# A change to a kernel

A Trainium2 kernel in raw Bass. Each change is traced through the code before it is run; then its result is given, and at the end why.

## The inputs

From the reference program:

~~~python
kernel_name = 'mk_conv_seq_d2_conv_nchw512_80eca2'
~~~

The reference program's inputs, by name, type and shape:

~~~text
x: float32 [8, 512, 32, 32]
L0_conv_Wq: float32 [512, 512]
L0_conv_bq: float32 [512]
L0_conv_Wk: float32 [512, 512]
L0_conv_bk: float32 [512]
L0_conv_Wv: float32 [512, 512]
L0_conv_bv: float32 [512]
L0_conv_Wo: float32 [512, 512]
L0_conv_bo: float32 [512]
L0_conv_gamma: float32 [512]
L0_conv_beta: float32 [512]
L1_conv_gamma: float32 [512]
L1_conv_beta: float32 [512]
L1_conv_w_qkv: float32 [1536, 512]
L1_conv_b_qkv: float32 [1536]
L1_conv_w_proj: float32 [512, 512]
L1_conv_b_proj: float32 [512]
~~~

## The kernel

This version passes the check below. Parts that the changes do not touch are left out, as marked.

~~~python
from contextlib import ExitStack
import numpy as np
import concourse.bass as bass
from concourse import mybir
F32 = mybir.dt.float32
F32R = mybir.dt.float32r
BF16 = mybir.dt.bfloat16
ALU = mybir.AluOpType
ACT = mybir.ActivationFunctionType
AX_X = mybir.AxisListType.X
B, C, N = 8, 512, 1024
P = 128
HEADS = 8
D = C // HEADS
CT = C // P
NT = N // P
HALF = 512
NH = N // HALF
# ... lines 19 to 24 stand in the diff
class Arena:
    def __init__(self, tensor, size):
        self.tensor, self.size, self.at = tensor, size, 0
    def take(self, *shape):
        n = int(np.prod(shape))
        assert self.at + n <= self.size, (self.at, n, self.size)
        view = self.tensor[:, self.at:self.at + n]
        self.at += n
        if len(shape) > 1:
            names = "abcdef"[:len(shape)]
            view = view.rearrange(f"p ({' '.join(names)}) -> p {' '.join(names)}",
                                  **dict(zip(names[1:], shape[1:])))
        return view
def f(ap):
    return ap.bitcast(F32)
def build(nc, x, wq_t, wv_t, wk, wo_t, bq0, bv0, bk0, bo0, gamma0, beta0, gamma1, beta1, w1, bqkv1, bproj1, out):
    y_dram = nc.dram_tensor("y_dram", [B, C, N], F32).ap()
    w1_dram = nc.dram_tensor("w1_dram", [GRAN, P, 2, CT, P], F32R).ap()
    x_v = x.rearrange("b (j p) n -> b p j n", p=P)
    y_v = y_dram.rearrange("b (j p) n -> b p j n", p=P)
# ... lines 45 to 49 left out
    with ExitStack() as ctx:
        def sb(name, shape, dt):
            return ctx.enter_context(nc.sbuf_tensor(name, shape, dt))
        def sem(name):
            return ctx.enter_context(nc.semaphore(name))
        R_SIZE, A_SIZE = 152 * 256, 50 * 256
        r_all = sb("r_all", [P, R_SIZE], F32R)
        a_all = sb("a_all", [P, A_SIZE], F32)
# ... lines 58 to 70 stand in the diff
        stats = a0.take(CT, B * NH, 6)
        group_avg = a0.take(P)
        w32 = y32.rearrange("p a j n -> p a (j n)").rearrange("p a (j m) -> p a j m", j=CT)
# ... lines 74 to 76 left out
        xn = r1.take(2, CT, N)
        q_a = r1.take(2, 2, N)
        k_a = r1.take(2, 2, N)
        k_b = r1.take(2, 2, N)
        q_b = r1.take(2, N)
        hid = r1.take(2, CT, N)
        v_t = a1.take(NT, C)
# ... lines 84 to 93 stand in the diff
        ones64 = s.take(D)
        max2 = s.take(2, NT, NH)
        max_cols = s.take(4, 32)
# ... lines 97 to 100 left out
        gn_in = s.take(CT, B)
        gn_mean = s.take(CT, B)
        x1_mean = s.take(CT, B)
# ... lines 104 to 113 stand in the diff
            return psum[i // 2][:, i % 2, :]
        w_loaded = [sem("w_loaded0"), sem("w_loaded1")]
        consts_loaded = sem("consts_loaded")
        x_loaded = [sem(f"x_loaded{h}") for h in range(NH)]
        y_stored = [sem(f"y_stored{h}") for h in range(NH)]
        w_hi_done = sem("w_hi_done")
        w_lo_done = sem("w_lo_done")
        consts_ready = sem("consts_ready")
        dve_step = sem("dve_step")
        pool_step = sem("pool_step")
        x_hi_done = sem("x_hi_done")
        x_lo_done = sem("x_lo_done")
        ring_full = sem("ring_full")
# ... lines 127 to 133 stand in the diff
        c_ready = sem("c_ready")
        y_full = sem("y_full")
        y_ready = sem("y_ready")
# ... lines 137 to 142 left out
        gn_averaged = sem("gn_averaged")
        norm_ready = sem("norm_ready")
        var_ready = sem("var_ready")
# ... lines 146 to 151 stand in the diff
        xn_lo_done = sem("xn_lo_done")
        work_full = sem("work_full")
        work_free = sem("work_free")
# ... lines 155 to 164 left out
        hid_hi_done = sem("hid_hi_done")
        hid_lo_done = sem("hid_lo_done")
        res_loaded = sem("res_loaded")
# ... lines 168 to 175 stand in the diff
        QK, SMAX, SUMS = 2 * NH, 2 * NT * NH, NH
        WORK0 = QK + SMAX + 1 + NT
        WORK = PAIRS * (QK + SMAX + 1 + SUMS) + NT + CT * NH
# ... lines 179 to 182 left out
        def sums_used(b, p, last):
            if p == 0:
                return b * WORK + (WORK0 - CT * NH - (NT - 5))
            return b * WORK + (WORK0 + p * (NEXT + SUMS) + (0 if last and p == PAIRS - 1 else QK // 2))
        def proj_used(b, t, last):
# ... lines 188 to 194 left out
        ONE = 1
        class Tally:
# ... lines 197 to 200 left out
            def next(self):
                self.n += 1
                return self.base + self.n, bank(6 + self.n % 2)
            def upto(self, n=0):
# ... lines 205 to 215 stand in the diff
                sp.dma_start(to, of).then_inc(consts_loaded, 16)
            for to, of in ((bo_c, bo0), (bk_c, bk0), (g0_c, gamma0), (b0_c, beta0), (g1_c, gamma1), (b1_c, beta1),
                           (bp_c, bproj1), (bqkv_c, bqkv1)):
                with nc.allow_non_contiguous_dma(reason="a bias column, 2 KB in all"):
                    sp.dma_start(to, column(of)).then_inc(consts_loaded, 16)
# ... lines 221 to 241 stand in the diff
            def load_stream(slot, first):
                sp.dma_start(f(w_s[:, slot].rearrange("p g a j m -> p g (a j m)")), pieces(first, 2)).then_inc(ws_loaded[slot], 16)
            def load_y(b, us_):
                for u in us_:
                    if u >= 2:
                        sp.wait_ge(xn_lo_done, b * NH * CT + u - 1)
# ... lines 248 to 256 stand in the diff
                sp.wait_ge(work_full, qk_used(b, 0))
                load_stream(0, 6)
                sp.wait_ge(work_full, qk_used(b, 1))
                load_stream(1, 10 if last else 0)
                if not last:
                    load_y(b + 1, range(2))
                if not last:
                    load_y(b + 1, range(2, NH * CT))
                sp.wait_ge(work_full, qk_used(b, 2))
                load_stream(0, 8)
                if not last:
                    sp.wait_ge(work_full, qk_used(b, 3))
                    load_stream(1, 10)
                sp.wait_ge(pv_done, ONE + (b + 1) * PAIRS * NT)
                sp.wait_ge(sum_step, ONE + (b + 1) * PAIRS * 2 * (NT - 1))
                sp.dma_start(res32, y_v[b]).then_inc(res_loaded, 16)
                for o in range(CT):
                    sp.wait_ge(work_free, proj_used(b, (o + 1) * NH, last))
# ... lines 275 to 283 left out
        def _(pool):
# ... lines 285 to 323 left out
            for h in range(2):
                pad = slice(D - h * D, 2 * D - h * D)
                pick = slice(D - h * D, D - h * D + NT)
                for to, value in ((q_b[pad, h], 0.0), (k_b[pad, 0, h], 0.0), (k_b[pad, 1, h], 0.0),
# ... lines 328 to 330 left out
                    pool.memset(f(to), value).then_inc(pads_ready, 1)
                    n += 1
            def batch1(b, last):
                for p in range(PAIRS):
                    for i in range(1, NT):
                        for h in range(2):
                            if i == 1 and h == 0:
                                pool.wait_ge(work_full, sums_used(b, p, last))
                            pool.wait_ge(probs_ready, ONE + b * PAIRS * 2 * NT + p * 2 * NT + 2 * i + h + 1)
                            pool.wait_ge(sum_step, ONE + b * PAIRS * 2 * (NT - 1) + p * 2 * (NT - 1) + 2 * (i - 1) + h)
                            pool.tensor_tensor(p_sum[:, h], probs[:, 0, h] if i == 1 else p_sum[:, h],
                                               probs[:, i % 2, h], ALU.add).then_inc(sum_step, 1)
            with pool.Fori(0, B - 1) as b:
                batch1(b, False)
# ... lines 345 to 379 stand in the diff
                    act.wait_ge(y_counted, b * NH * CT)
# ... lines 381 to 394 stand in the diff
                of_k, cols = i // 2, slice(i % 2 * HALF, (i % 2 + 1) * HALF)
                bias = bqkv_c[:, of_k * CT + pair:of_k * CT + pair + 1]
                to = (q_a, k_a)[of_k]
                for h in range(2):
                    rows_ = slice(h * D, h * D + D)
                    act.activation(to[rows_, par, h, cols], ps[rows_, :], ACT.Identity, bias=bias[rows_]).then_inc(qk_hi_done, 1)
                if of_k:
                    act.wait_ge(qk_hi_done, 2 * (count + i + 1))
                    for h in range(2):
                        rows_, others = slice(h * D, h * D + D), slice(D - h * D, 2 * D - h * D)
                        act.activation(k_a[others, par, h, cols], f(k_a[rows_, par, h, cols]), ACT.Copy).then_inc(k_twice, 1)
            def q_b_hi(par):
                for h in range(2):
                    rows_ = slice(h * D, h * D + D)
                    act.activation(q_b[rows_, h], f(q_a[rows_, par, h]), ACT.Copy).then_inc(q_b_ready, 1)
            def hid_hi(b, pair, h):
                cols = slice(h * HALF, (h + 1) * HALF)
                act.wait_ge(o_normed, ONE + b * PAIRS * NH + pair * NH + h + 1)
                act.activation(hid[:, HI, pair, cols], o32[:, cols], ACT.Identity,
                               bias=bqkv_c[:, 2 * CT + pair:2 * CT + pair + 1]).then_inc(hid_hi_done, 1)
            for i, (v, root) in enumerate(((bn_var, bn_scale), (gn_in, gn_tmp))):
                act.wait_ge(var_ready, i + 1)
                act.activation(root, v, ACT.Sqrt).then_inc(root_ready, 1)
            act.sem_inc(probs_ready, ONE)
# ... lines 419 to 425 stand in the diff
            def batch1(b, last):
                work.start(b)
                for p in range(PAIRS):
                    more = p < PAIRS - 1 or not last
# ... lines 430 to 434 left out
                    for i in range(NT):
                        for h in range(2):
                            act.wait_ge(scores_full, pairs * 2 * NT + 2 * i + h + 1)
                            if h == 0 and i >= 2:
                                act.wait_ge(pv_done, ONE + pairs * NT + i - 1)
                            if i >= 2:
                                act.wait_ge(sum_step, ONE + pairs * 2 * (NT - 1) + 2 * (max(i - 2, 1) - 1) + h + 1)
# ... lines 442 to 475 left out
                    act.wait_ge(hid_lo_done, ONE + pairs * NH)
                    act.wait_ge(pv_done, ONE + (pairs + 1) * NT)
                    act.activation(o32, psum[2][:, :, :].rearrange("p a n -> p (a n)"), ACT.Copy).then_inc(o_ready, 1)
# ... lines 479 to 483 left out
                                   bias=res_bias[:, o:o + 1]).then_inc(res_scaled, 1)
            with act.Fori(0, B - 1) as b:
                batch1(b, False)
# ... lines 487 to 523 stand in the diff
                        dve.wait_ge(m_split, b * 2 * CT)
                    for e in range(2):
                        part = slice(e * D, e * D + D)
                        of = bank(g)[part, g % 2 * P + e * D:g % 2 * P + e * D + D]
                        dve.tensor_copy(ms[part, HI, g, part], of).then_inc(dve_step, 1)
                    dve.wait_ge(dve_step, b * STEPS + FIRST + 2 * g + 2)
                    for e in range(2):
                        part = slice(e * D, e * D + D)
                        of = bank(g)[part, g % 2 * P + e * D:g % 2 * P + e * D + D]
# ... lines 533 to 568 stand in the diff
                steps += 1
                ins.then_inc(dve_step, 1)
                dve.wait_ge(dve_step, steps)
            def invert(root, v, tmp):
                then(dve.reciprocal(root, root))
                then(dve.tensor_tensor(tmp, root, root, ALU.mult))
                then(dve.tensor_tensor(tmp, tmp, v, ALU.mult))
                then(dve.tensor_scalar(tmp, tmp, -0.5, 1.5, ALU.mult, ALU.add))
                then(dve.tensor_tensor(root, root, tmp, ALU.mult))
# ... lines 578 to 580 left out
            for j in range(CT):
                dve.bn_aggr(bn_mv[:, j], stats[:, j].rearrange("p a k -> p (a k)")).then_inc(dve_step, 1)
                for b in range(B):
                    dve.bn_aggr(mean_var[:, j, b], stats[:, j, b * NH:(b + 1) * NH].rearrange("p a k -> p (a k)")).then_inc(dve_step, 1)
            steps += CT * (B + 1)
            dve.wait_ge(dve_step, steps)
# ... lines 587 to 594 left out
            dve.tensor_tensor(x1_mean, x1_mean, wide(bn_bias), ALU.add).then_inc(gn_moved, 1)
# ... lines 596 to 600 left out
            then(dve.tensor_tensor(gn_in, mean_var[:, :, :, 1], wide(bn_scale), ALU.mult))
            then(dve.tensor_tensor(gn_in, gn_in, wide(bn_scale), ALU.mult))
            dve.tensor_tensor(gn_in, gn_in, gn_tmp, ALU.add).then_inc(gn_moved, 1)
            dve.wait_ge(gn_averaged, 2)
            dve.tensor_scalar(gn_in, bank(7)[:, 0:CT * B].rearrange("p (j b) -> p j b", b=B), EPS, None, ALU.add).then_inc(var_ready, 1)
            dve.wait_ge(root_ready, 2)
            invert(gn_tmp, gn_in, root_tmp.rearrange("p (j b) -> p j b", b=B))
            then(dve.tensor_tensor(gn_tmp, gn_tmp, wide(g1_c), ALU.mult))
            then(dve.tensor_tensor(xn_scale, gn_tmp, wide(bn_scale), ALU.mult))
            then(dve.tensor_tensor(xn_bias, wide(bn_bias), gn_mean, ALU.subtract))
            then(dve.tensor_tensor(xn_bias, xn_bias, gn_tmp, ALU.mult))
            then(dve.memset(max_cols, 0.0))
# ... lines 613 to 619 stand in the diff
                j, cols = u // NH, slice(u % NH * HALF, (u % NH + 1) * HALF)
                dve.wait_ge(xn_hi_done, b * NH * CT + u + 1)
                dve.tensor_tensor(xn[:, LO, j, cols], y_half[:, u % 2], f(xn[:, HI, j, cols]), ALU.subtract).then_inc(xn_lo_done, 1)
            def qk_lo(pair, par, i, count):
                n, ps = work.next()
                dve.wait_ge(qk_hi_done, 2 * (count + i + 1))
                of_k, cols = i // 2, slice(i % 2 * HALF, (i % 2 + 1) * HALF)
                bias = bqkv_c[:, of_k * CT + pair:of_k * CT + pair + 1]
                for h in range(2):
                    rows_, others = slice(h * D, h * D + D), slice(D - h * D, 2 * D - h * D)
                    to = k_b[rows_, par, h, cols] if of_k else q_a[others, par, h, cols]
                    ins = dve.scalar_tensor_tensor(out=to, in0=ps[rows_, :], scalar=bias[rows_],
# ... lines 632 to 634 left out
            def max_tile(t):
                n, ps = work.next()
                h, tile, half = t // (NT * NH), t // NH % NT, t % NH
# ... lines 638 to 642 left out
            def max_rows(pairs):
# ... lines 644 to 646 left out
                for h in range(2):
                    of = ps[32 * h:32 * h + NT, 0:P].unsqueeze(1).to_broadcast([NT, NT, P])
                    to = q_b[D - h * D:D - h * D + NT, h].rearrange("p (j t) -> p j t", j=NT)
                    ins = dve.tensor_tensor(to, of, mask[32 * h:32 * h + NT, :, :], ALU.mult)
                ins.then_inc(work_free, 1)
            def v_tile(b, i):
# ... lines 653 to 656 left out
                dve.tensor_copy(v_t[:, i], ps).then_inc(work_free, 1)
            def normalise(b, pair, h):
                n, ps = work.next()
                cols, halves = slice(h * HALF, (h + 1) * HALF), b * PAIRS * NH + pair * NH + h
                dve.wait_ge(work_full, n)
                dve.wait_ge(o_normed, ONE + halves)
                dve.reciprocal(recip, ps).then_inc(work_free, 1)
                if h == 0:
                    dve.wait_ge(o_ready, ONE + b * PAIRS + pair + 1)
                dve.wait_ge(work_free, n)
                dve.tensor_tensor(o32[:, cols], o32[:, cols], recip, ALU.mult).then_inc(o_normed, 1)
            def hid_lo(b, pair, h):
                cols = slice(h * HALF, (h + 1) * HALF)
                dve.wait_ge(hid_hi_done, b * PAIRS * NH + pair * NH + h + 1)
                dve.scalar_tensor_tensor(out=hid[:, LO, pair, cols], in0=o32[:, cols],
                                         scalar=bqkv_c[:, 2 * CT + pair:2 * CT + pair + 1],
                                         in1=f(hid[:, HI, pair, cols]), op0=ALU.add, op1=ALU.subtract).then_inc(hid_lo_done, 1)
            dve.sem_inc(hid_lo_done, ONE)
# ... lines 675 to 685 stand in the diff
                max_tile(t)
            max_join()
# ... lines 688 to 690 left out
            def batch1(b, last):
                work.start(b)
                for p in range(PAIRS):
                    more = p < PAIRS - 1 or not last
# ... lines 695 to 733 left out
                for t in range(CT * NH):
                    n, ps = work.next()
                    o, cols = t // NH, slice(t % NH * HALF, (t % NH + 1) * HALF)
                    dve.wait_ge(work_full, n)
                    dve.wait_ge(res_scaled, b * CT + o + 1)
                    dve.tensor_tensor(res32[:, o, cols], ps, res32[:, o, cols], ALU.add).then_inc(work_free, 1)
            with dve.Fori(0, B - 1) as b:
# ... lines 741 to 743 left out
        def _(pe):
            def product(to, pairs):
# ... lines 746 to 807 stand in the diff
                          start=True, stop=True).then_inc(gn_averaged, 1)
            work = Tally()
# ... lines 810 to 814 left out
            def qk_tile(slot, i):
                piece, cols = i // 2, slice(i % 2 * HALF, (i % 2 + 1) * HALF)
                product(next_tile(), [(w_s[:, slot, piece, w, j], xn[:, m, j, cols])
                                      for j in range(CT) for w, m in THREE]).then_inc(work_full, 1)
            def max_tile(par, t):
                h, tile, half = t // (NT * NH), t // NH % NT, t % NH
                pe.matmul(next_tile(), q_a[:, par, h, tile * P:(tile + 1) * P],
                          k_a[:, par, h, half * HALF:(half + 1) * HALF], start=True, stop=True).then_inc(work_full, 1)
            def max_turn(pairs):
                pe.wait_ge(max_ready, pairs + 1)
                pe.transpose(next_tile()[:, 0:P], max_cols.rearrange("p h t -> p (h t)"), eye).then_inc(work_full, 1)
# ... lines 826 to 828 left out
            def scores(pairs, par, i, between):
                for h in range(2):
                    pe.wait_ge(probs_ready, ONE + pairs * 2 * NT + 2 * max(i - 1, 0) + (h + 1 if i else 0))
                    keys = slice(i * P, (i + 1) * P)
                    for first, (k, q) in ((True, (k_a[:, par, h, keys], q_a[:, par, h])), (False, (k_b[:, par, h, keys], q_b[:, h]))):
                        for half in range(NH):
                            last = pe.matmul(psum[h][:, half], k, q[:, half * HALF:(half + 1) * HALF], start=first, stop=not first)
# ... lines 836 to 838 left out
            def weigh(b, p, i, between):
# ... lines 840 to 843 left out
                for half in range(NH):
                    for h in range(2):
                        head = slice((2 * p + h) * D, (2 * p + h + 1) * D)
                        last = pe.matmul(psum[2][h * D:(h + 1) * D, half], v_t[:, i, head],
# ... lines 848 to 851 left out
            def sums(pairs, half):
                ps = next_tile()
                pe.wait_ge(sum_step, ONE + (pairs + 1) * 2 * (NT - 1))
                for h in range(2):
                    last = pe.matmul(ps[h * D:(h + 1) * D, :], ones64, p_sum[:, h, half * HALF:(half + 1) * HALF],
# ... lines 857 to 872 left out
            def batch1(b, last):
# ... lines 874 to 918 left out
                for t in range(CT * NH):
                    o, cols = t // NH, slice(t % NH * HALF, (t % NH + 1) * HALF)
# ... lines 921 to 958 left out
~~~

## The check

Each version is built for the chip and then run in the instruction-level simulator with its race detector on. The run must end, and the outputs must be finite and agree with the reference within bounds. A version can fail by a data race, a semaphore race, a deadlock, NaN or inf, wrong values, a read of memory that it has not written, or a refusal by the build. The simulator fills memory that was never written with NaN and refuses most reads of bytes that still belong to an earlier tile.

## Change 1, to the kernel above

~~~diff
--- before.py
+++ after.py
@@ -19,6 +19,7 @@
 GROUPS = 32
 GC = C // GROUPS
 EPS = 1e-5
+XT_SLOTS = 4
 GRAN = 16
 HI, LO = 0, 1
 THREE = ((HI, HI), (HI, LO), (LO, HI))
@@ -58,13 +59,15 @@
         r0, a0 = Arena(r_all, R_SIZE), Arena(a_all, A_SIZE)
         w_q, w_v, w_k, w_o = (r0.take(2, CT, C) for _ in range(4))
         xs = r0.take(2, CT, N)
-        ks, vs = r0.take(2, 2, C), r0.take(2, 2, C)
-        us, a_s = r0.take(2, CT, C), r0.take(2, CT, C)
+        xt = r0.take(XT_SLOTS, 2, C)
+        gs = us = r0.take(2, CT, C)
+        ts = a_s = r0.take(2, CT, C)
         ms = r0.take(2, CT, P)
         gran_s = r0.take(2, CT, P)
         x32 = a0.take(CT, N)
         y32 = a0.take(2, CT, HALF)
-        kv32 = a0.take(2, C)
+        stage32 = a0.take(2, C)
+        row2 = a0.take(C)
         bias_rows = a0.take(2, C)
         eye_wide = a0.take(C + C - P)
         gran32 = a0.take(CT, P)
@@ -84,10 +87,11 @@
         probs = a1.take(2, 2, N)
         res32 = probs.rearrange("p a h n -> p (a h) n")
         y_half = a1.take(2, HALF)
+        y_first = v_t.rearrange("p (j h) n -> p j (h n)", j=CT)
         p_sum = a1.take(2, N)
         o32 = a1.take(N)
         recip = a1.take(HALF)
-        SMALL = 720
+        SMALL = 724
         small = sb("small", [P, SMALL], F32)
         s = Arena(small, SMALL)
         eye = s.take(P)
@@ -104,10 +108,11 @@
         gn_tmp = s.take(CT, B)
         xn_scale, xn_bias = s.take(CT, B), s.take(CT, B)
         bn_scale, bn_bias, res_bias = s.take(CT), s.take(CT), s.take(CT)
-        c_sum, c_vec = s.take(CT), s.take(CT)
+        c_sum, c_vec, s_col = s.take(CT), s.take(CT), s.take(CT)
         bo_c, bk_c, g0_c, b0_c, g1_c, b1_c, bp_c = (s.take(CT) for _ in range(7))
         bqkv_c = s.take(3 * CT)
         bk_s = sb("bk_s", [P, CT, 2], F32R)
+        s_s = sb("s_s", [P, CT, 2], F32R)
         mask = sb("mask", [64, NT, P], BF16)
         psum = [ctx.enter_context(nc.psum_tensor(f"psum{i}", [P, 2, HALF], F32)) for i in range(4)]
         def bank(i):
@@ -127,7 +132,11 @@
         ring_free = sem("ring_free")
         hi_done = sem("hi_done")
         lo_done = sem("lo_done")
-        kv_used = sem("kv_used")
+        xt_used = sem("xt_used")
+        x_summed = sem("x_summed")
+        g_full = sem("g_full")
+        u_full = sem("u_full")
+        u_ready = sem("u_ready")
         m_full = sem("m_full")
         m_split = sem("m_split")
         c_full = sem("c_full")
@@ -146,6 +155,7 @@
         root_ready = sem("root_ready")
         wv1_loaded = sem("wv1_loaded")
         ws_loaded = [sem("ws_loaded0"), sem("ws_loaded1")]
+        y_first_loaded = sem("y_first_loaded")
         y_half_loaded = [sem("y_half_loaded0"), sem("y_half_loaded1")]
         xn_made = sem("xn_made")
         xn_hi_done = sem("xn_hi_done")
@@ -168,8 +178,9 @@
         res_scaled = sem("res_scaled")
         out_stored = [sem("out_stored0"), sem("out_stored1")]
         block = ctx.enter_context(nc.Block())
-        KV, U0, A0, RING0 = 2 * NT, 2 * NT, 2 * NT + CT, 2 * NT + 2 * CT
-        FREE0 = KV + CT
+        T0, U0, A0, RING0 = NT, NT + CT, NT + 2 * CT, NT + 3 * CT
+        G_S, T_S, U_S, A_S, SPLITS = NT, NT + CT, NT + 2 * CT, NT + 3 * CT, NT + 4 * CT
+        AHEAD = 3
         def ring_bank(t):
             return bank(4 + t % 4)
         PAIRS = CT
@@ -205,11 +216,11 @@
                 return self.base + self.n - n
         @block.sync
         def _(sp):
-            weights = (wq_t, wv_t, wk, wo_t)
+            for h in range(NH):
+                sp.dma_start(x32[:, :, h * HALF:(h + 1) * HALF], x_v[0, :, :, h * HALF:(h + 1) * HALF]).then_inc(x_loaded[h], 16)
+            weights = (wv_t, wq_t, wo_t, wk)
             for w in range(2):
                 sp.dma_start(w32[:, w], rows(weights[w])).then_inc(w_loaded[w], 16)
-            for h in range(NH):
-                sp.dma_start(x32[:, :, h * HALF:(h + 1) * HALF], x_v[0, :, :, h * HALF:(h + 1) * HALF]).then_inc(x_loaded[h], 16)
             for i, (to, of) in enumerate((
                     (bias_rows[:, 0], bq0.rearrange("(a n) -> a n", a=1).to_broadcast([P, C])),
                     (bias_rows[:, 1], bv0.rearrange("(a n) -> a n", a=1).to_broadcast([P, C])))):
@@ -221,21 +232,24 @@
             for w in range(2, 4):
                 sp.wait_ge(w_lo_done, w - 1)
                 sp.dma_start(w32[:, w % 2], rows(weights[w])).then_inc(w_loaded[w % 2], 16)
-            with sp.Fori(0, B - 1) as b:
-                for h in range(NH):
-                    sp.wait_ge(x_lo_done, b * NH + h + 1)
-                    cols = slice(h * HALF, (h + 1) * HALF)
-                    sp.dma_start(x32[:, :, cols], x_v[b + 1, :, :, cols]).then_inc(x_loaded[h], 16)
+            def store_y(b):
                 for h in range(NH):
                     sp.wait_ge(y_ready, b * NH * CT + (h + 1) * CT)
                     sp.dma_start(y_v[b, :, :, h * HALF:(h + 1) * HALF], y32[:, h]).then_inc(y_stored[h], 16)
+            def x_free(b):
+                sp.wait_ge(x_lo_done, (b + 1) * CT)
+                sp.wait_ge(ring_full, b * RING0 + NT)
+            with sp.Fori(0, B - 1) as b:
+                x_free(b)
+                for h in range(NH):
+                    cols = slice(h * HALF, (h + 1) * HALF)
+                    sp.dma_start(x32[:, :, cols], x_v[b + 1, :, :, cols]).then_inc(x_loaded[h], 16)
+                store_y(b)
+            x_free(B - 1)
             for h in range(NH):
-                sp.wait_ge(y_ready, (B - 1) * NH * CT + (h + 1) * CT)
-                sp.dma_start(y_v[B - 1, :, :, h * HALF:(h + 1) * HALF], y32[:, h]).then_inc(y_stored[h], 16)
-            for h in range(NH):
-                sp.wait_ge(y_stored[h], 16 * B)
-            for half in out_stored:
-                sp.sem_inc(half, ONE)
+                sp.wait_ge(y_stored[h], 16 * (B - 1))
+            sp.dma_start(y_first, y_v[0]).then_inc(y_first_loaded, 16)
+            sp.wait_ge(m_full, B * CT)
             sp.wait_ge(gran_stored, GRAN * 16)
             def pieces(first, n):
                 return f(w1_dram[first:first + n].rearrange("g p a j m -> p g (a j m)"))
@@ -248,9 +262,13 @@
                     src = y_v[b, :, u // NH, u % NH * HALF:(u % NH + 1) * HALF]
                     sp.dma_start(y_half[:, u % 2], src).then_inc(y_half_loaded[u % 2], 16)
             load_stream(1, 0)
-            load_y(0, range(NH * CT))
             sp.dma_start(f(w_v1.rearrange("p g a j m -> p g (a j m)")), pieces(3 * CT, CT)).then_inc(wv1_loaded, 16)
             load_stream(0, 2)
+            store_y(B - 1)
+            for h in range(NH):
+                sp.wait_ge(y_stored[h], 16 * B)
+            for half in out_stored:
+                sp.sem_inc(half, ONE)
             sp.wait_ge(work_full, QK)
             load_stream(1, 4)
             def batch1(b, last):
@@ -345,35 +363,41 @@
             batch1(B - 1, True)
         @block.scalar
         def _(act):
-            for w, to in enumerate((w_q, w_v)):
-                act.wait_ge(w_loaded[w], 16)
-                act.activation(to[:, HI], w32[:, w], ACT.Copy).then_inc(w_hi_done, 1)
-            def later_weights():
-                for w, to in ((2, w_k), (3, w_o)):
-                    act.wait_ge(w_loaded[w % 2], 32)
-                    act.activation(to[:, HI], w32[:, w % 2], ACT.Copy).then_inc(w_hi_done, 1)
-            def batch(b, first):
-                for h in range(NH):
-                    cols = slice(h * HALF, (h + 1) * HALF)
-                    act.wait_ge(x_loaded[h], b * 16 + 16)
-                    if not first:
-                        act.wait_ge(y_full, b * NH * CT - CT * (NH - 1 - h))
-                    act.activation(xs[:, HI, :, cols], x32[:, :, cols], ACT.Copy).then_inc(x_hi_done, 1)
+            def hi(to, of):
+                act.activation(to, of, ACT.Copy).then_inc(hi_done, 1)
+            def w_hi(w):
+                act.wait_ge(w_loaded[w % 2], 16 * (w // 2 + 1))
+                act.activation((w_v, w_q, w_o, w_k)[w][:, HI], w32[:, w % 2], ACT.Copy).then_inc(w_hi_done, 1)
+            def xt_hi(b, n, first=False):
+                act.wait_ge(ring_full, b * RING0 + n + 1)
+                if not first or n >= XT_SLOTS:
+                    act.wait_ge(xt_used, b * NT + n - XT_SLOTS + 1)
+                hi(xt[:, n % XT_SLOTS, HI], ring_bank(n))
+            def batch(b, first, last):
+                for n in range(0 if first else AHEAD, NT):
+                    xt_hi(b, n, first)
+                    if 3 <= n < 3 + CT:
+                        if n == 3 and not first:
+                            act.wait_ge(y_full, b * NH * CT)
+                        act.activation(xs[:, HI, n - 3], x32[:, n - 3], ACT.Copy).then_inc(x_hi_done, 1)
+                    if first and n in (3, 5):
+                        w_hi(n // 2 - 1)
+                for g in range(CT):
+                    act.wait_ge(g_full, b * CT + g + 1)
+                    hi(gs[:, HI, g], bank(g))
                 if first:
-                    later_weights()
-                for t in range(KV):
-                    act.wait_ge(ring_free, b * FREE0 + t + 1)
-                    if t // 2 < 2:
-                        act.wait_ge(m_full, b * CT)
-                    else:
-                        act.wait_ge(kv_used, b * (NT - 1) + t // 2 - 1)
-                    act.activation((ks, vs)[t % 2][:, t // 2 % 2, HI], kv32[:, t % 2], ACT.Copy).then_inc(hi_done, 1)
+                    w_hi(2)
+                for o in range(CT):
+                    act.wait_ge(ring_free, b * 2 * CT + o + 1)
+                    hi(ts[:, HI, o], stage32[:, o % 2])
+                if first:
+                    w_hi(3)
                 for g in range(CT):
                     act.wait_ge(ring_full, b * RING0 + U0 + g + 1)
-                    act.activation(us[:, HI, g], ring_bank(U0 + g), ACT.Copy).then_inc(hi_done, 1)
+                    hi(us[:, HI, g], ring_bank(U0 + g))
                 for g in range(CT):
-                    act.wait_ge(ring_free, b * FREE0 + KV + g + 1)
-                    act.activation(a_s[:, HI, g], kv32[:, g % 2], ACT.Copy).then_inc(hi_done, 1)
+                    act.wait_ge(ring_free, b * 2 * CT + CT + g + 1)
+                    hi(a_s[:, HI, g], stage32[:, g % 2])
                 act.wait_ge(c_ready, b + 1)
                 for h in range(NH):
                     act.wait_ge(y_stored[h], b * 16)
@@ -381,14 +405,19 @@
                     for o in range(CT):
                         act.wait_ge(y_full, b * NH * CT + h * CT + o + 1)
                         act.activation(y32[:, h, o], bank(o), ACT.Identity, bias=c_vec[:, o:o + 1]).then_inc(y_ready, 1)
-            batch(0, True)
-            with act.Fori(1, B) as b:
-                batch(b, False)
+                    if h == 0 and not last:
+                        for n in range(AHEAD):
+                            xt_hi(b + 1, n)
+            batch(0, True, False)
+            with act.Fori(1, B - 1) as b:
+                batch(b, False, False)
+            batch(B - 1, False, True)
             work = Tally()
-            def norm_half(b, u):
+            def norm_half(b, u, first=False):
                 j, cols = u // NH, slice(u % NH * HALF, (u % NH + 1) * HALF)
                 act.wait_ge(xn_made, b * NH * CT + u + 1)
-                act.activation(xn[:, HI, j, cols], y_half[:, u % 2], ACT.Copy).then_inc(xn_hi_done, 1)
+                of = y_first[:, j, cols] if first else y_half[:, u % 2]
+                act.activation(xn[:, HI, j, cols], of, ACT.Copy).then_inc(xn_hi_done, 1)
             def qk_hi(b, pair, par, i, count):
                 n, ps = work.next()
                 act.wait_ge(work_full, n)
@@ -419,7 +448,7 @@
             act.sem_inc(o_ready, ONE)
             act.wait_ge(norm_ready, 1)
             for u in range(NH * CT):
-                norm_half(0, u)
+                norm_half(0, u, True)
             for i in range(QK):
                 qk_hi(0, 0, 0, i, 0)
             q_b_hi(0)
@@ -487,37 +516,63 @@
             batch1(B - 1, True)
         @block.vector
         def _(dve):
-            def split_w(w, to):
+            def split_w(w):
+                to = (w_v, w_q, w_o, w_k)[w]
                 dve.wait_ge(w_hi_done, w + 1)
                 dve.tensor_tensor(to[:, LO], w32[:, w % 2], f(to[:, HI]), ALU.subtract).then_inc(w_lo_done, 1)
-            split_w(0, w_q)
-            split_w(1, w_v)
-            dve.wait_ge(consts_loaded, 10 * 16)
-            dve.tensor_copy(bk_s[:, :, HI], bk_c).then_inc(dve_step, 1)
-            dve.wait_ge(dve_step, 1)
-            dve.tensor_tensor(bk_s[:, :, LO], bk_c, f(bk_s[:, :, HI]), ALU.subtract).then_inc(dve_step, 1)
             dve.wait_ge(consts_ready, 1)
-            FIRST, STEPS = 2, 4 * CT // 2 + 1
-            def batch(b, first):
-                for h in range(NH):
-                    cols = slice(h * HALF, (h + 1) * HALF)
-                    dve.wait_ge(x_hi_done, b * NH + h + 1)
-                    dve.tensor_tensor(xs[:, LO, :, cols], x32[:, :, cols], f(xs[:, HI, :, cols]),
-                                      ALU.subtract).then_inc(x_lo_done, 1)
+            FIRST, STEPS = 2, 2 * CT + 1
+            def lo(to, of, hi_part):
+                dve.tensor_tensor(to, of, f(hi_part), ALU.subtract).then_inc(lo_done, 1)
+            def xt_lo(b, n):
+                dve.wait_ge(hi_done, b * SPLITS + n + 1)
+                to = xt[:, n % XT_SLOTS]
+                lo(to[:, LO], ring_bank(n), to[:, HI])
+            def batch(b, first, last):
+                for n in range(0 if first else AHEAD, NT):
+                    xt_lo(b, n)
+                    j = n - 3
+                    if 0 <= j < CT:
+                        if j == 0:
+                            dve.wait_ge(x_summed, b * (CT + 2))
+                            if first:
+                                for h in range(NH):
+                                    dve.wait_ge(x_loaded[h], 16)
+                        dve.reduce_sum(s_col[:, j:j + 1], x32[:, j], AX_X).then_inc(x_summed, 1)
+                        dve.wait_ge(x_hi_done, b * CT + j + 1)
+                        dve.tensor_tensor(xs[:, LO, j], x32[:, j], f(xs[:, HI, j]), ALU.subtract).then_inc(x_lo_done, 1)
+                    if first and n in (3, 5):
+                        split_w(n // 2 - 1)
+                dve.wait_ge(x_summed, b * (CT + 2) + CT)
+                dve.tensor_copy(s_s[:, :, HI], s_col).then_inc(x_summed, 1)
+                dve.wait_ge(x_summed, b * (CT + 2) + CT + 1)
+                dve.tensor_tensor(s_s[:, :, LO], s_col, f(s_s[:, :, HI]), ALU.subtract).then_inc(x_summed, 1)
+                for g in range(CT):
+                    dve.wait_ge(hi_done, b * SPLITS + G_S + g + 1)
+                    lo(gs[:, LO, g], bank(g), gs[:, HI, g])
                 if first:
-                    split_w(2, w_k)
-                    split_w(3, w_o)
-                def kv_lo(t):
-                    dve.wait_ge(hi_done, b * RING0 + t + 1)
-                    to = (ks, vs)[t % 2][:, t // 2 % 2]
-                    dve.tensor_tensor(to[:, LO], kv32[:, t % 2], f(to[:, HI]), ALU.subtract).then_inc(lo_done, 1)
-                for t in range(KV):
-                    dve.wait_ge(ring_full, b * RING0 + t + 1)
-                    dve.wait_ge(lo_done, b * RING0 + max(0, t - 1))
-                    dve.tensor_tensor(kv32[:, t % 2], ring_bank(t), bias_rows[:, t % 2], ALU.add).then_inc(ring_free, 1)
-                    if t:
-                        kv_lo(t - 1)
-                kv_lo(KV - 1)
+                    split_w(2)
+                    dve.wait_ge(consts_loaded, 10 * 16)
+                    dve.tensor_copy(bk_s[:, :, HI], bk_c).then_inc(dve_step, 1)
+                    dve.wait_ge(dve_step, 1)
+                    dve.tensor_tensor(bk_s[:, :, LO], bk_c, f(bk_s[:, :, HI]), ALU.subtract).then_inc(dve_step, 1)
+                dve.wait_ge(u_full, 2 * b + 1)
+                dve.scalar_tensor_tensor(out=row2[0:2], in0=bias_rows[0:2, 1], scalar=N / 2, in1=bank(3)[0:2, :],
+                                         op0=ALU.mult, op1=ALU.add).then_inc(u_ready, 1)
+                def t_lo(o):
+                    dve.wait_ge(hi_done, b * SPLITS + T_S + o + 1)
+                    lo(ts[:, LO, o], stage32[:, o % 2], ts[:, HI, o])
+                for o in range(CT):
+                    dve.wait_ge(ring_full, b * RING0 + T0 + o + 1)
+                    if not first or o >= 2:
+                        dve.wait_ge(lo_done, b * SPLITS + (T_S + o - 1 if o >= 2 else 0))
+                    dve.scalar_tensor_tensor(out=stage32[:, o % 2], in0=bias_rows[:, 1], scalar=s_col[:, o:o + 1],
+                                             in1=ring_bank(T0 + o), op0=ALU.mult, op1=ALU.add).then_inc(ring_free, 1)
+                    if o:
+                        t_lo(o - 1)
+                t_lo(CT - 1)
+                if first:
+                    split_w(3)
                 for g in range(CT):
                     dve.wait_ge(m_full, b * CT + g + 1)
                     if g == 0:
@@ -533,36 +588,43 @@
                         dve.tensor_tensor(ms[part, LO, g, part], of, f(ms[part, HI, g, part]),
                                           ALU.subtract).then_inc(m_split, 1)
                 for g in range(CT):
-                    dve.wait_ge(hi_done, b * RING0 + U0 + g + 1)
-                    dve.tensor_tensor(us[:, LO, g], ring_bank(U0 + g), f(us[:, HI, g]), ALU.subtract).then_inc(lo_done, 1)
+                    dve.wait_ge(hi_done, b * SPLITS + U_S + g + 1)
+                    lo(us[:, LO, g], ring_bank(U0 + g), us[:, HI, g])
+                dve.wait_ge(u_full, 2 * b + 2)
+                dve.wait_ge(u_ready, 2 * b + 1)
+                dve.tensor_copy(row2[0:2], bank(3)[0:2, :]).then_inc(u_ready, 1)
                 def a_lo(g):
-                    dve.wait_ge(hi_done, b * RING0 + A0 + g + 1)
-                    dve.tensor_tensor(a_s[:, LO, g], kv32[:, g % 2], f(a_s[:, HI, g]), ALU.subtract).then_inc(lo_done, 1)
+                    dve.wait_ge(hi_done, b * SPLITS + A_S + g + 1)
+                    lo(a_s[:, LO, g], stage32[:, g % 2], a_s[:, HI, g])
                 for g in range(CT):
                     dve.wait_ge(ring_full, b * RING0 + A0 + g + 1)
-                    dve.wait_ge(lo_done, b * RING0 + A0 + max(0, g - 1))
-                    dve.tensor_tensor(kv32[:, g % 2], ring_bank(A0 + g), eye_wide[:, C - P - g * P:2 * C - P - g * P],
+                    dve.wait_ge(lo_done, b * SPLITS + A_S + max(0, g - 1))
+                    dve.tensor_tensor(stage32[:, g % 2], ring_bank(A0 + g), eye_wide[:, C - P - g * P:2 * C - P - g * P],
                                       ALU.add).then_inc(ring_free, 1)
                     if g:
                         a_lo(g - 1)
                 a_lo(CT - 1)
                 dve.wait_ge(c_full, b + 1)
                 dve.wait_ge(c_ready, b)
-                dve.reduce_sum(c_sum, bank(3)[:, 0:2 * CT].rearrange("p (o t) -> p o t", t=2), AX_X).then_inc(dve_step, 1)
+                dve.tensor_copy(c_sum, bank(2)[:, 0:2 * CT].rearrange("p (o t) -> p o t", t=2)[:, :, 0]).then_inc(dve_step, 1)
                 dve.wait_ge(dve_step, b * STEPS + FIRST + STEPS)
                 dve.wait_ge(y_ready, b * NH * CT)
                 dve.tensor_tensor(c_vec, c_sum, bo_c, ALU.add).then_inc(c_ready, 1)
                 for h in range(NH):
                     for o in range(CT):
                         dve.wait_ge(y_ready, b * NH * CT + h * CT + o + 1)
-                        if first:
-                            to = stats[:, o, h, :]
+                        if first or last:
+                            to = stats[:, o, b * NH + h, :]
                         else:
                             to = stats[:, o, bass.ds(b * NH + h, 1), :].rearrange("p a k -> p (a k)")
                         dve.bn_stats(to, y32[:, h, o]).then_inc(y_counted, 1)
-            batch(0, True)
-            with dve.Fori(1, B) as b:
-                batch(b, False)
+                    if h == 0 and not last:
+                        for n in range(AHEAD):
+                            xt_lo(b + 1, n)
+            batch(0, True, False)
+            with dve.Fori(1, B - 1) as b:
+                batch(b, False, False)
+            batch(B - 1, False, True)
             steps = FIRST + B * STEPS
             def then(ins):
                 nonlocal steps
@@ -613,7 +675,7 @@
             dve.tensor_tensor(xn_bias, xn_bias, wide(b1_c), ALU.add).then_inc(norm_ready, 1)
             work = Tally()
             def norm(b, u):
-                dve.wait_ge(y_half_loaded[u % 2], b * (NH * CT // 2 * 16) + (u // 2 + 1) * 16)
+                dve.wait_ge(y_half_loaded[u % 2], b * (NH * CT // 2 * 16) - NH * CT // 2 * 16 + (u // 2 + 1) * 16)
                 at = [v[:, u // NH, bass.ds(b, 1)] for v in (xn_scale, xn_bias)]
                 dve.tensor_scalar(y_half[:, u % 2], y_half[:, u % 2], at[0], at[1], ALU.mult, ALU.add).then_inc(xn_made, 1)
             def norm_lo(b, u):
@@ -675,11 +737,16 @@
             dve.sem_inc(o_normed, ONE)
             dve.wait_ge(pads_ready, 10)
             dve.wait_ge(norm_ready, 1)
-            norm(0, 0)
-            for u in range(1, NH * CT + 1):
+            dve.wait_ge(y_first_loaded, 16)
+            for u in range(NH * CT + 1):
                 if u < NH * CT:
-                    norm(0, u)
-                norm_lo(0, u - 1)
+                    j, cols = u // NH, slice(u % NH * HALF, (u % NH + 1) * HALF)
+                    dve.tensor_scalar(y_first[:, j, cols], y_first[:, j, cols], xn_scale[:, j, 0:1], xn_bias[:, j, 0:1],
+                                      ALU.mult, ALU.add).then_inc(xn_made, 1)
+                if u:
+                    j, cols = (u - 1) // NH, slice((u - 1) % NH * HALF, ((u - 1) % NH + 1) * HALF)
+                    dve.wait_ge(xn_hi_done, u)
+                    dve.tensor_tensor(xn[:, LO, j, cols], y_first[:, j, cols], f(xn[:, HI, j, cols]), ALU.subtract).then_inc(xn_lo_done, 1)
             for i in range(QK):
                 qk_lo(0, 0, i, 0)
             for t in range(SMAX):
@@ -746,62 +813,110 @@
                 for i, (w, m) in enumerate(pairs):
                     last = pe.matmul(to, w, m, start=(i == 0), stop=(i == len(pairs) - 1))
                 return last
-            def batch(b, first):
-                def m_products(n):
-                    pe.wait_ge(lo_done, b * RING0 + 2 * n + 2)
-                    if n == 0:
-                        pe.wait_ge(y_ready, b * NH * CT)
+            def transpose_x(b, n, first=False):
+                if n % (NT // NH) == 0:
+                    pe.wait_ge(x_loaded[n // (NT // NH)], b * 16 + 16)
+                if n >= 4:
+                    pe.wait_ge(lo_done, b * SPLITS + n - 3)
+                elif not first:
+                    pe.wait_ge(lo_done, b * SPLITS + n - 3)
+                for j in range(CT):
+                    last = pe.transpose(ring_bank(n)[:, j * P:(j + 1) * P], x32[:, j, n * P:(n + 1) * P], eye)
+                last.then_inc(ring_full, 1)
+            def four_tiles(to, split0, bank_free, stationary, moving, done):
+                def step(o, j):
+                    for i, (w, m) in enumerate(THREE):
+                        last = pe.matmul(to(o), stationary(w, j, o), moving(m, j), start=(j == 0 and i == 0),
+                                         stop=(j == CT - 1 and i == 2))
+                    return last
+                for j in range(2):
+                    pe.wait_ge(lo_done, split0 + j + 1)
+                    for o in range(CT):
+                        if j == 0 and bank_free:
+                            bank_free(o)
+                        step(o, j)
+                pe.wait_ge(lo_done, split0 + CT)
+                for o in range(CT):
+                    step(o, 2)
+                    step(o, 3).then_inc(done, 1)
+            def batch(b, first, last_batch):
+                def gram(n):
+                    pe.wait_ge(lo_done, b * SPLITS + n + 1)
+                    for g in range(CT):
+                        if n == 0 and not first:
+                            pe.wait_ge(y_ready, b * NH * CT - CT + g + 1)
+                        for i, (w, m) in enumerate(THREE):
+                            last = pe.matmul(bank(g), xt[:, n % XT_SLOTS, w, g * P:(g + 1) * P], xt[:, n % XT_SLOTS, m],
+                                             start=(n == 0 and i == 0), stop=(n == NT - 1 and i == 2))
+                        if n == NT - 1:
+                            last.then_inc(g_full, 1)
+                        elif g == CT - 1:
+                            last.then_inc(xt_used, 1)
+                if first:
+                    for n in range(AHEAD):
+                        transpose_x(b, n, first)
+                for n in range(NT):
+                    if n + AHEAD < NT:
+                        transpose_x(b, n + AHEAD, first)
+                    gram(n)
+                    if n == NT - 1:
+                        pe.sem_inc(xt_used, 1)
+                if first:
+                    pe.wait_ge(w_lo_done, 1)
+                pe.wait_ge(lo_done, b * SPLITS + NT)
+                four_tiles(lambda o: ring_bank(T0 + o), b * SPLITS + G_S, None,
+                           lambda w, j, o: gs[:, w, j, o * P:(o + 1) * P], lambda m, j: w_v[:, m, j], ring_full)
+                pe.wait_ge(x_summed, (b + 1) * (CT + 2))
+                product(bank(3)[0:2, :], [(s_s[:, j], w_v[:, m, j]) for j in range(CT) for m in (HI, LO)]).then_inc(u_full, 1)
+                if first:
+                    pe.wait_ge(w_lo_done, 2)
+                for o in range(CT):
+                    pe.wait_ge(lo_done, b * SPLITS + T_S + o + 1)
+                    if o == 0:
+                        pe.wait_ge(u_ready, 2 * b + 1)
                     for g in range(CT):
                         window = slice(g // 2 * 2 * P, (g // 2 + 1) * 2 * P)
-                        for i, (v, k) in enumerate(THREE):
-                            last = pe.matmul(bank(g)[:, 0:2 * P], vs[:, n % 2, v, g * P:(g + 1) * P],
-                                             ks[:, n % 2, k, window], start=(n == 0 and i == 0),
-                                             stop=(n == NT - 1 and i == 2))
-                        if n == NT - 1:
-                            last.then_inc(m_full, 1)
-                        elif g == CT - 1:
-                            last.then_inc(kv_used, 1)
-                if first:
-                    pe.wait_ge(w_lo_done, 2)
-                for n in range(NT):
-                    if n % (NT // NH) == 0:
-                        pe.wait_ge(x_lo_done, b * NH + n // (NT // NH) + 1)
-                    for which, w in enumerate((w_q, w_v)):
-                        t = 2 * n + which
-                        pe.wait_ge(ring_free, b * FREE0 + max(0, t - 3))
-                        product(ring_bank(t), [(xs[:, i, j, n * P:(n + 1) * P], w[:, k, j])
-                                               for j in range(CT) for i, k in THREE]).then_inc(ring_full, 1)
-                    if n:
-                        m_products(n - 1)
-                m_products(NT - 1)
+                        for i, (t, w) in enumerate(THREE):
+                            pe.matmul(bank(g)[:, 0:2 * P], ts[:, t, o, g * P:(g + 1) * P], w_q[:, w, o, window],
+                                      start=(o == 0 and i == 0), stop=False)
+                        if o == CT - 1:
+                            pe.matmul(bank(g)[:, 0:2 * P], row2[0:2, g * P:(g + 1) * P], bias_rows[0:2, 0, window],
+                                      start=False, stop=True).then_inc(m_full, 1)
                 if first:
                     pe.wait_ge(w_lo_done, 4)
                 for g in range(CT):
                     pe.wait_ge(m_split, b * 2 * CT + 2 * g + 2)
-                    if g == 0:
-                        pe.wait_ge(ring_free, b * FREE0 + KV)
                     product(ring_bank(U0 + g), [(ms[:, i, g], w_o[:, k, g]) for i, k in THREE]).then_inc(ring_full, 1)
-                pe.wait_ge(lo_done, b * RING0 + U0 + CT)
-                for g in range(CT):
-                    product(ring_bank(A0 + g), [(w_k[:, i, j, g * P:(g + 1) * P], us[:, k, j])
-                                                for j in range(CT) for i, k in THREE]).then_inc(ring_full, 1)
+                for j in range(CT):
+                    pe.wait_ge(lo_done, b * SPLITS + U_S + j + 1)
+                    for m in (HI, LO):
+                        last = pe.matmul(bank(3)[0:2, :], bk_s[:, j], us[:, m, j], start=(j == 0 and m == HI),
+                                         stop=(j == CT - 1 and m == LO))
+                last.then_inc(u_full, 1)
+                four_tiles(lambda o: ring_bank(A0 + o), b * SPLITS + U_S, None,
+                           lambda w, j, o: w_k[:, w, j, o * P:(o + 1) * P], lambda m, j: us[:, m, j], ring_full)
+                pe.wait_ge(u_ready, 2 * b + 2)
                 for o in range(CT):
-                    last = product(bank(3)[:, 2 * o:2 * o + 2], [(us[:, i, j, o * P:(o + 1) * P], bk_s[:, j])
-                                                                 for j in range(CT) for i in (HI, LO)])
+                    last = pe.matmul(bank(2)[:, 2 * o:2 * o + 2], row2[0:2, o * P:(o + 1) * P], ones64[0:2, 0:2],
+                                     start=True, stop=True)
                 last.then_inc(c_full, 1)
-                pe.wait_ge(lo_done, b * RING0 + RING0)
-                for h in range(NH):
-                    for o in range(CT):
-                        i = h * CT + o
-                        if i == 3:
-                            pe.wait_ge(c_ready, b + 1)
-                        if i >= CT:
-                            pe.wait_ge(y_ready, b * NH * CT + i - CT + 1)
-                        product(bank(o), [(a_s[:, w, j, o * P:(o + 1) * P], xs[:, m, j, h * HALF:(h + 1) * HALF])
-                                          for j in range(CT) for w, m in THREE]).then_inc(y_full, 1)
-            batch(0, True)
-            with pe.Fori(1, B) as b:
-                batch(b, False)
+                def c_read(o):
+                    if o == 2:
+                        pe.wait_ge(c_ready, b + 1)
+                four_tiles(bank, b * SPLITS + A_S, c_read, lambda w, j, o: a_s[:, w, j, o * P:(o + 1) * P],
+                           lambda m, j: xs[:, m, j, 0:HALF], y_full)
+                if not last_batch:
+                    for n in range(AHEAD):
+                        transpose_x(b + 1, n)
+                for o in range(CT):
+                    pe.wait_ge(y_ready, b * NH * CT + o + 1)
+                    product(bank(o), [(a_s[:, w, j, o * P:(o + 1) * P], xs[:, m, j, HALF:N])
+                                      for j in range(CT) for w, m in THREE]).then_inc(y_full, 1)
+            pe.wait_ge(consts_ready, 1)
+            batch(0, True, False)
+            with pe.Fori(1, B - 1) as b:
+                batch(b, False, False)
+            batch(B - 1, False, True)
             for i, of in enumerate((x1_mean, gn_in)):
                 pe.wait_ge(gn_moved, i + 1)
                 pe.matmul(bank(6 + i)[:, 0:CT * B], group_avg, of.rearrange("p j b -> p (j b)"),
~~~

### Trace

1. Hunks in order.
 - `XT_SLOTS = 4` is added.
 - R arena: `ks, vs` become `xt`; `gs`/`us` share bytes, and so do `ts`/`a_s`. A arena: `kv32` becomes `stage32`, and `row2` is new.
 - `y_first` is a view of `v_t`; `s_col`, `s_s` and SMALL 724 are new.
 - Semaphores: `kv_used` is removed; `xt_used`, `x_summed`, `g_full`, `u_full`, `u_ready` and `y_first_loaded` are added. Counts become RING0 = 20 and SPLITS = 24.
 - SP loads x first, loads the weights as v, q, o, k, refills x32 after `x_free`, loads `y_first`, and stores the last y later.
 - ACT and DVE split the transposed x, the Gram matrix and T; DVE also makes column sums.
 - PE transposes x into banks 4-7, forms the Gram matrix in banks 0-3, then T, M, U, A and y.

2. Space. R arena: weights 16384 + xs 8192 + xt 4096 + gs 4096 + ts 4096 + ms 1024 + gran_s 1024 = 38912 words, exactly 152 * 256. A arena: 4096 + 4096 + 1024 + 512 + 1024 + 896 + 512 + 384 + 128 = 12672, under 12800. SMALL grows by 4 for `s_col` (CT = 4). All three fit.

3. Counts on the ring. Per batch `ring_full` gets 8 transposes + 4 T + 4 U + 4 A = 20 = RING0. `lo_done` and `hi_done` get 8 + 4 * 4 = 24 = SPLITS. Tiles 0, 8, 12 and 16 all fall on bank 4. For the early `transpose_x(b + 1, 0)` the wait is `(b+1)*24 - 3`, which is batch b's A split 0, the last reader of bank 4. The banks are protected.

4. `xt_used`. Gram steps 0..6 increment on a matmul, and step 7 through `pe.sem_inc(xt_used, 1)`, which does not show matmul completion. Could ACT overwrite slot 3 while gram(7) reads it? Before writing batch b+1's slots, ACT has passed `act.wait_ge(g_full, b * CT + g + 1)` for every g, and those increments sit on gram(7)'s own last matmuls. That line closes it.

5. Refill of x32. `x_free(b)` waits `x_lo_done` at (b+1)*4 and `ring_full` at b*20+8. The first covers the ACT reads (DVE waits `x_hi_done`) and DVE's own; the second covers all eight transposes. Writers after readers are ordered.

6. Readers after the writer: who waits for the x halves? SP sends columns 0:512 with `x_loaded[0]` and columns 512:1024 with `x_loaded[1]`. In PE, `if n % (NT // NH) == 0: pe.wait_ge(x_loaded[n // (NT // NH)], ...)` waits half 0 at n = 0 and half 1 at n = 4. Transposes 0..3 read only x32 columns 0:512.

7. ACT, first batch, by hand. n = 0, 1, 2: `xt_hi` waits `ring_full` 1, 2, 3. n = 3: `xt_hi(0, 3, True)` waits `ring_full` >= 4, with no `xt_used` wait because n < XT_SLOTS. Then, as 3 <= n < 7 and `first` skips the `y_full` wait, it issues `act.activation(xs[:, HI, 0], x32[:, 0], ACT.Copy)`. That source is all 1024 columns, including 512:1024. ACT never waits `x_loaded` in the new code; the removed loop had `act.wait_ge(x_loaded[h], b * 16 + 16)` per half.

8. Does another chain bring half 1 to ACT? `ring_full` = 4 comes from transpose 3, issued by PE in loop trip 0, before trip 1 issues `transpose_x(b, 4)` with its `x_loaded[1]` wait. PE has therefore observed only half 0, and the increment cannot carry half 1. DVE does wait both halves under `if first:`, but ACT waits nothing from DVE there: at n = 3 there is no `xt_used`, and `w_hi` comes after the xs copy. Nor does the issue order of the two SP loads help: the Trainium skill's DMA page says completion is not FIFO per issuing engine, and half 1 is issued after half 0 in any case. The ACT read of x32 columns 512:1024 and the DMA write of those bytes are unordered.

9. Middle batch, b = 3. ACT at n = 3 waits `ring_full` 64, `xt_used` 24 and `y_full` 24. All three can be met before `x_loaded[1]` reaches 64, since PE waits for that only at transpose 4, which gives `ring_full` 65. On DVE, `xt_lo(b, 3)` waits `hi_done` 76, `if first` is false, and `dve.reduce_sum(s_col[:, 0:1], x32[:, 0], AX_X)` reads all 1024 columns without a wait on half 1. From n = 4 on, `ring_full` carries half 1, so only j = 0 is exposed, in every batch on ACT and in batches 1..7 on DVE.

10. Remaining hand-offs.
 - `row2`: s_s is [P, 2] per j, so bank 3 gets a hi and a lo row. Adding `N / 2` times bv to each gives N*bv + s'Wv over a K = 2 product. The algebra holds.
 - Bank 3 is free by then, since `four_tiles` first waited for all G splits.
 - c_vec in bank 2 is protected from y by `c_read` at o == 2.
 - `y_first` over `x32` (if a1 starts at 0) follows `x_free(B - 1)` and `y_stored` 16*7.
 - Stream loads follow `m_full` B*CT; the placement of `w_s` and `w_v1` is on left-out lines.
 - The Pool's wait before the pads is also left out.

11. Deadlock. SP order: x(0), weights 0 and 1, constants, weights 2 and 3 after splits 0 and 1 (ACT and DVE reach those at n = 3 and 5), then the loop. The early transposes of b+1 need x(b+1), which SP issues before `store_y(b)`, and ACT's `xt_hi(b + 1, n)` follows the first half's `y_ready`. No cycle appears.

12. Weighing. The first fault met is in batch 0: ACT copies x32[:, 0] with only half 0 known to have landed. Depending on timing the bytes may also be unwritten, but no schedule has an ordering for this pair, so the race detector should report it. Later batches repeat it on ACT and DVE. Forecast: a data race between the second x load and the ACT copy into xs at j = 0.

Verdict before the run: it fails with a data race (chance of passing: 6 in 100).

### Result

The version failed with a data race.

~~~text
RaceCondition: Single-core race (core 0)
READ(a_all) without proper synchronization with prior op WRITE(a_all) that updates x_loaded1 to 16, but this READ only waited on x_loaded1 >= 0. The prior op is SDMA packets on HWDGE queue of SP (qSPDynamicHW) engines 0,1,2,3,4,5,6,7,8,9,10,11,12,13,14,15 (#1 on engine 0).
Prior Instruction I-53 :  SP DMACopy out=[dt.float32@a_all_set+512:[[12800, 128], [1024, 4], [1, 512]]] in=[dt.float32@x_set+512:[[1024, 128], [131072, 4], [1, 512]]] queue=qSPDynamicHW mode=Copy oob_is_err=True cce_op=AluOpType.bypass single_packet=False ant_dge_precooked=True  update:S[x_loaded1]+=16
Current Instruction I-981 : ACT Activation out=[dt.float32r@r_all_set+16384:[[38912, 128], [1, 1024]]] in=[dt.float32@a_all_set:[[12800, 128], [1, 1024]], 0, 1, 0] func=ActivationFunctionType.Copy  update:S[x_hi_done]++1
~~~

## Trying a fix

Steps 7, 8 and 9 found this fault. I-53 is SP's batch 0 load of the second half, raising x_loaded1 to 16; I-981 is ACT's copy of x32[:, 0], all 1024 columns, knowing only x_loaded1 >= 0. Both halves must be awaited there in every batch, and before DVE's reduce_sum beyond batch 0.

~~~diff
--- before.py
+++ after.py
@@ -378,4 +378,7 @@
                     xt_hi(b, n, first)
                     if 3 <= n < 3 + CT:
+                        if n == 3:
+                            for h in range(NH):
+                                act.wait_ge(x_loaded[h], b * 16 + 16)
                         if n == 3 and not first:
                             act.wait_ge(y_full, b * NH * CT)
@@ -536,7 +539,6 @@
                         if j == 0:
                             dve.wait_ge(x_summed, b * (CT + 2))
-                            if first:
-                                for h in range(NH):
-                                    dve.wait_ge(x_loaded[h], 16)
+                            for h in range(NH):
+                                dve.wait_ge(x_loaded[h], b * 16 + 16)
                         dve.reduce_sum(s_col[:, j:j + 1], x32[:, j], AX_X).then_inc(x_summed, 1)
                         dve.wait_ge(x_hi_done, b * CT + j + 1)
~~~

Each half brings 16 per batch, so b * 16 + 16 names batch b's load on both engines. The next refill waits x_lo_done, which follows both waits, so no count runs ahead. SP issues both halves before store_y, so no cycle arises. The remaining risks are faults that the race hid: the sequencer's increment of xt_used beside those on matmuls, and the setting of ones64 on left-out lines. These are outweighed by the otherwise consistent counts. Chance of passing: 77 in 100.

The patched version passed the check.

The run confirms the ordering in the simulator; the patched version was not run on a chip. The patch cures the fault and keeps the change. "Both halves must be awaited there in every batch" is too strong: `ring_full` already carries half 0 from transpose 0, so only the half 1 waits are needed. No run tested the DVE hunk alone. The forecast's doubt about `ones64` rested on left-out lines.

## Why change 1 failed

The deciding rule comes from the code and the Trainium skill's DMA page: DMA data has landed only when the full semaphore increment has arrived, so a reader that waits for it, itself or through a chain, is ordered after the load. Before the change ACT waited `x_loaded[h]` and copied only that half, and DVE read the half after `x_hi_done`. A chip would be harmed too: ACT could copy bytes that the load has not yet written.

The trace in hindsight. Steps 7 and 8 decided it. Step 9's counts recompute: 64, 24, 24, 65 and 76. Its DVE exposure in later batches is what the second repair hunk closes; no failing run of it is shown. Two phrases are false. In step 3, A split 0 is not "the last reader of bank 4": `a_lo(0)` reads `stage32`, and the bank's last reader is DVE's add of `eye_wide` for g = 0, which `ring_free` and `hi_done` order before that split, so the bank is still protected. The other is in step 10: "c_vec in bank 2". Bank 2 holds the product that DVE copies into `c_sum`; `c_vec` is a slice of the SBUF arena `s`. The `c_ready` wait still covers that read. Step 10 also rested on left-out lines for the start of a1, the placement of `w_s` and `w_v1`, and the Pool's wait. The pass of the patched version settles the deadlock question of step 11 and the left-out doubts for the simulator alone.

To carry over. When a change replaces a per-half copy by one that spans both halves of a split DMA, check that each reading engine waits for both load semaphores, directly or, for each half, through a chain of increments and waits that begins with an increment ordered after a wait for that half.
